# Gated recurrence, causal multi-head attention and squared-ReLU channel mixing over 4096 tokens

A Trainium2 kernel in raw Bass, and a series of changes to it. Each change is traced through the code, then its result is given.

The kernel runs three phases, with five-engine barriers between them and one stream of instructions per engine. The first phase pipelines eight chunks of 512 tokens over ten trips: `pe` runs the jobs of `FIRST` through four PSUM slots, `act` and `dve` read the slots, and `pool` computes the inverse deviations and some products. In the attention phase the four compute engines walk one static list, `ORDER`, of maxima, shifts, scores, value products and outputs, with scores in a ring of three PSUM banks and probabilities in three SBUF buffers. The last phase pipelines the chunks again for the projection, a normalization and the channel mix. Semaphore counts order every hand-over of a buffer between engines.

## The inputs

The reference program's inputs, by name, type and shape:

~~~text
L0_attn_a_x: float32 [1, 4096, 256]
L0_attn_a_Wi: float32 [256, 256]
L0_attn_a_bi: float32 [256]
L0_attn_a_Wf: float32 [256, 256]
L0_attn_a_bf: float32 [256]
L0_attn_a_Wo: float32 [256, 256]
L0_attn_a_bo: float32 [256]
L0_attn_a_Ws: float32 [256, 256]
L0_attn_a_bs: float32 [256]
L0_attn_a_gamma: float32 [256]
L0_attn_a_beta: float32 [256]
L0_attn_b_Wq: float32 [256, 256]
L0_attn_b_bq: float32 [256]
L0_attn_b_Wk: float32 [256, 256]
L0_attn_b_bk: float32 [256]
L0_attn_b_Wv: float32 [256, 256]
L0_attn_b_bv: float32 [256]
L0_attn_b_Wo: float32 [256, 256]
L0_attn_b_bo: float32 [256]
L0_ffn_W_r: float32 [256, 256]
L0_ffn_W_k: float32 [256, 256]
L0_ffn_W_v: float32 [256, 256]
L0_ffn_mu_r: float32 [256]
L0_ffn_mu_k: float32 [256]
~~~

## The kernel

This version passes the check below. Parts that the changes do not touch are left out, as marked.

~~~python
from contextlib import ExitStack
import numpy as np
import concourse.bass as bass
from concourse import mybir
F32 = mybir.dt.float32
BF16 = mybir.dt.bfloat16
ALU = mybir.AluOpType
ACT = mybir.ActivationFunctionType
AX = mybir.AxisListType
P = 128
TOKENS, DIM = 4096, 256
CHUNK = 512
CHUNKS = TOKENS // CHUNK
TT = CHUNK // P
CT = DIM // P
HEADS, HD = 16, 16
HG = 4
GROUPS = HEADS // HG
EPS = 1e-5
SCALE = HD ** -0.5
MASKED = -1e30
SLOT = CT * CHUNK
Q_PARTS = (0, 0, 1, 0, 2, 1)
K_PARTS = (0, 1, 0, 2, 0, 1)
SCORE_ROWS = HD * len(Q_PARTS)
MAX_ROWS = 3 * HG
STACK = SCORE_ROWS + MAX_ROWS
VW = HD + 1
SPAN = 1024
STEPS = [(g, c if g % 2 == 0 else CHUNKS - 1 - c) for g in range(GROUPS) for c in range(CHUNKS)]
def first_jobs():
    order = []
    for t in range(CHUNKS + 2):
        for name, c in (("yT", t - 1), ("r", t - 2), ("k", t - 2), ("x1T", t), ("kv", t - 2), ("f", t), ("i", t),
                        ("s", t), ("o", t), ("x3T", t - 2), ("x2T", t - 1), ("q", t - 2), ("kk", t - 2),
                        ("v", t - 2)):
            if 0 <= c < CHUNKS:
                order.append((name, c))
    return order
def last_jobs():
    order = []
    for t in range(CHUNKS + 2):
        for name, c in (("x4T", t - 1), ("aT", t), ("kv", t - 2), ("proj", t), ("r", t - 1), ("k", t - 1)):
            if 0 <= c < CHUNKS:
                order.append((name, c))
    return order
def attention_order():
    LEAD = 10
    spans = []
    for s, (g, c) in enumerate(STEPS):
        for qt in range(TT):
            for h in range(HG):
                keys = (c * TT + qt + 1) * P
                for a in range(0, keys, SPAN):
                    spans.append((s, qt, h, a, min(a + SPAN, keys)))
    upto = [sum(1 for x in spans if x[0] <= s) for s in range(len(STEPS))]
    order, done, shifts = [], 0, 0
    pending = []
    def run_maxima(target):
        nonlocal done
        while done < min(target, len(spans)):
            order.append(("max", *spans[done]))
            done += 1
            if done in upto:
                pending.append([upto.index(done), 2])
    def run_shifts(upto_step=None):
        nonlocal shifts
        while pending and (pending[0][1] <= 0 or (upto_step is not None and pending[0][0] <= upto_step)):
            order.append(("shift", pending.pop(0)[0]))
    run_maxima(upto[0])
    tiles = 0
    for s, (g, c) in enumerate(STEPS):
        run_shifts(s)
        n = TT * (c + 1)
        following = (upto[s + 1] - upto[s]) if s + 1 < len(STEPS) else 0
        for j in range(n):
            target = upto[s] + LEAD + following * (j + 1) // n
            target = min(target, upto[min(s + 2, len(STEPS) - 1)])
            half = done + max(0, target - done) // 2
            order += [("scores", s, j, tiles, h) for h in range(HG - 1)]
            run_maxima(half)
            if tiles:
                order.append(("pv", tiles - 1))
            order.append(("scores", s, j, tiles, HG - 1))
            run_maxima(target)
            if j == 1 and s:
                order.append(("out", s - 1))
            for x in pending:
                x[1] -= 1
            run_shifts()
            tiles += 1
    order.append(("pv", tiles - 1))
    order.append(("out", len(STEPS) - 1))
    return order
def build(nc, x, Wi, bi, Wf, bf, Wo_gate, bo_gate, Ws, bs, gamma, beta, WqT, bq, WkT, bk, WvT, bv, WoT, bo,
          WrT, WkfT, WvfT, mu_r, mu_k, out):
    with ExitStack() as ctx:
        def sb(name, shape, dt=F32):
            return ctx.enter_context(nc.sbuf_tensor(name, shape, dt))
        def sem(name):
            return ctx.enter_context(nc.semaphore(name))
# ... lines 102 to 105 left out
        COL = {n: k for k, n in enumerate(("f", "i", "s", "o", "aq", "ak", "mu_r", "mu_k", "om_r", "om_k"))}
        ident = sb("ident", [P, P])
        ident_b = sb("ident_b", [P, P], BF16)
        mask_b = sb("mask_b", [P, P], BF16)
        v_aug = sb("v_aug", [P, TOKENS // P, HEADS, VW])
        q_stack = sb("q_stack", [P, 3, HG, CHUNK], BF16)
        head_rows = sb("head_rows", [P, HG, CHUNK], BF16)
        stats = sb("stats", [P, TT, 6])
        mean_var = sb("mean_var", [P, 2, TT, 2])
# ... lines 115 to 121 left out
        BLK = TT * DIM
        arena = sb("arena", [P, 31 * BLK + 8])
        def blk(n, k=1):
            return arena[:, n * BLK:(n + k) * BLK]
        def tok(n):
            return blk(n).rearrange("p (t d) -> p t d", t=TT)
        def chan(n):
            return blk(n).rearrange("p (k t) -> p k t", k=CT)
# ... lines 130 to 141 left out
        WT = CHUNK + 1
        a_x2T = [arena[:, 27 * BLK + b * CT * WT:27 * BLK + (b + 1) * CT * WT].rearrange(
            "p (k t) -> p k t", k=CT) for b in range(2)]
        k_stack = blk(0, 16).bitcast(BF16).rearrange("p (b h t) -> p b h t", b=2, h=HG)
        probs = blk(16, 6).rearrange("p (b h t) -> p b h t", b=3, h=HG)
        oT = blk(22).rearrange("p (b t) -> p b t", b=2)
        attn = blk(23, 8).rearrange("p (t d) -> p t d", d=DIM)
        c_x = [tok(n) for n in (0, 1, 2, 3)]
        c_aT, c_xr, c_xk, c_k = (chan(n) for n in (4, 5, 6, 7))
        c_r, c_xn4 = tok(8), tok(9)
        c_x4T = [arena[:, 10 * BLK + b * CT * WT:10 * BLK + (b + 1) * CT * WT].rearrange(
            "p (k t) -> p k t", k=CT) for b in range(2)]
        psum = ctx.enter_context(nc.psum_tensor("psum", [P, 4 * SLOT], F32))
        def slot(n):
            return psum[:, n * SLOT:(n + 1) * SLOT]
        def slot_chan(n):
            return slot(n).rearrange("p (k t) -> p k t", k=CT)
        def slot_tok(n):
            return slot(n).rearrange("p (t d) -> p t d", t=TT)
        SCORE_RING = 3
        score_bank = [psum[:, 2 * SLOT + b * CHUNK:2 * SLOT + (b + 1) * CHUNK] for b in range(SCORE_RING)]
        pv_bank = psum[:, 2 * SLOT + 3 * CHUNK:4 * SLOT]
        q_dram = nc.dram_tensor("q_parts", (3, DIM, TOKENS), BF16, kind="Internal").ap()
        k_dram = nc.dram_tensor("k_parts", (3, DIM, TOKENS), BF16, kind="Internal").ap()
        x2_dram = nc.dram_tensor("x2_rows", (TOKENS, DIM), F32, kind="Internal").ap()
        gates_loaded, rest_loaded = sem("gates_loaded"), sem("rest_loaded")
        x_loaded = [sem(f"x_loaded{b}") for b in range(3)]
        consts_ready = sem("consts_ready")
        job_full = sem("job_full")
        z_ready, i_ready, rkv_ready = sem("z_ready"), sem("i_ready"), sem("rkv_ready")
        dve_step, pool_step = sem("dve_step"), sem("pool_step")
        stats_ready, rstd_ready = sem("stats_ready"), sem("rstd_ready")
        xn1_ready, x1T_ready = sem("xn1_ready"), sem("x1T_ready")
        f_ready, s_ready, o_ready = sem("f_ready"), sem("s_ready"), sem("o_ready")
        is_ready, h_ready, y_ready = sem("is_ready"), sem("h_ready"), sem("y_ready")
        x1_ready, xn2_ready, x2T_ready = sem("x1_ready"), sem("xn2_ready"), sem("x2T_ready")
        mix_ready, r_ready, relu_ready, k2_ready = (sem(n) for n in ("mix_ready", "r_ready", "relu_ready",
                                                                     "k2_ready"))
        x2_ready, x2_stored, xn3_ready, x3T_ready = (sem(n) for n in ("x2_ready", "x2_stored", "xn3_ready",
                                                                      "x3T_ready"))
# ... lines 182 to 188 left out
        span_reduced, attn_ready = sem("span_reduced"), sem("attn_ready")
        scored, exp_done, masked, pv_done = sem("scored"), sem("exp_done"), sem("masked"), sem("pv_done")
        shift_ready, shift_placed = sem("shift_ready"), sem("shift_placed")
        o_copied = sem("o_copied")
        c_loaded = [sem(f"c_loaded{b}") for b in range(4)]
        aT_ready, xn4_ready, x4T_ready = sem("aT_ready"), sem("xn4_ready"), sem("x4T_ready")
        c_mix, c_r_ready, c_relu, c_k2 = sem("c_mix"), sem("c_r_ready"), sem("c_relu"), sem("c_k2")
        c_out, stored = sem("c_out"), sem("stored")
        c_stats, c_rstd = sem("c_stats"), sem("c_rstd")
        c_full = sem("c_full")
        c_rkv, c_x3 = sem("c_rkv"), sem("c_x3")
        block = ctx.enter_context(nc.Block())
        FIRST, LAST, ORDER = first_jobs(), last_jobs(), attention_order()
        FIRST_N = {job: n for n, job in enumerate(FIRST)}
        LAST_N = {job: n for n, job in enumerate(LAST)}
        last_tile = []
        for g, c in STEPS:
            last_tile.append((last_tile[-1] if last_tile else 0) + TT * (c + 1))
        def barrier(eng, done):
            eng.drain().then_inc(done, 1)
            eng.wait_ge(done, 5)
        def rows(dram, c):
            return dram[c * CHUNK:(c + 1) * CHUNK, :].rearrange("(t p) d -> p t d", p=P)
        @block.sync
        def _(sp):
            def load_x(c):
                if c >= 3:
                    sp.wait_ge(x1_ready, c - 2)
                sp.dma_start(a_x[c % 3], rows(x, c)).then_inc(x_loaded[c % 3], 16)
            def vector(dst, v, s):
                sp.dma_start(cols[:, COL[dst], :], v.rearrange("(k p) -> p k", p=P),
                             allow_slow_non_contiguous=True).then_inc(s, 16)
            def matrix(dst, w, s):
                sp.dma_start(weights[dst][:], w.rearrange("(k p) e -> p k e", p=P)).then_inc(s, 16)
# ... lines 223 to 248 left out
            def load_k(g, b, c0, c1):
                for i, r in enumerate(K_PARTS):
                    src = k_dram[r, g * HG * HD:(g + 1) * HG * HD, c0 * CHUNK:c1 * CHUNK]
                    sp.dma_start(k_stack[HD * i:HD * (i + 1), g % 2, :, c0 * CHUNK:c1 * CHUNK],
                                 src.rearrange("(h d) t -> d h t", d=HD)).then_inc(k_loaded[b], 16)
                if g < 2:
                    for c in range(c0, c1):
                        sp.dma_start(k_stack[SCORE_ROWS:STACK, g % 2, :, c * CHUNK:(c + 1) * CHUNK],
                                     head_rows[SCORE_ROWS:STACK]).then_inc(k_loaded[b], 16)
            def load_q(s):
                g, c = STEPS[s]
                if s >= 3:
                    sp.wait_ge(scored, HG * last_tile[s - 3])
                for i, r in enumerate(Q_PARTS):
                    src = q_dram[r, g * HG * HD:(g + 1) * HG * HD, c * CHUNK:(c + 1) * CHUNK]
                    sp.dma_start(q_stack[HD * i:HD * (i + 1), s % 3],
                                 src.rearrange("(h d) t -> d h t", d=HD)).then_inc(q_loaded[s % 3], 16)
# ... lines 266 to 270 left out
            for s in range(len(STEPS)):
                if s % CHUNKS == 0 and s // CHUNKS + 1 < GROUPS:
                    if s:
                        sp.wait_ge(scored, HG * last_tile[s - 1])
                    load_k(s // CHUNKS + 1, 2 if s == 0 else (s // CHUNKS + 1) % 2, 0, CHUNKS)
                if s + 3 < len(STEPS):
                    load_q(s + 3)
            barrier(sp, phase_b_done)
            def load_c(c):
                if c >= 4:
                    sp.wait_ge(stored, 16 * (c - 3))
                sp.dma_start(c_x[c % 4], rows(x2_dram, c)).then_inc(c_loaded[c % 4], 16)
# ... lines 283 to 289 left out
            sp.wait_ge(stored, 16 * CHUNKS)
        @block.gpsimd
        def _(pool):
            steps = [0]
            def settle(ins):
                steps[0] += 1
                ins.then_inc(pool_step, 1)
                pool.wait_ge(pool_step, steps[0])
            lns = [0]
            def rstd_of(ready, done, first):
                n = lns[0]
                lns[0] += 1
                pool.wait_ge(ready, n - first + 1)
                settle(nc.gpsimd.tensor_scalar(var_eps[:, n % 2, :], mean_var[:, n % 2, :, 1], EPS, None, ALU.add))
                nc.gpsimd.tensor_tensor(rstd[:, n % 2, :], var_eps[:, n % 2, :], minus_half[:],
                                        ALU.pow).then_inc(done, 1)
            settle(nc.gpsimd.memset(minus_half[:], -0.5))
            rstd_of(stats_ready, rstd_ready, 0)
            ready = [0]
            def const(ins):
                ready[0] += 1
                ins.then_inc(consts_ready, 1)
                pool.wait_ge(consts_ready, ready[0])
            for m in (ident, ident_b):
                settle(nc.gpsimd.memset(m[:], 0.0))
                const(nc.gpsimd.affine_select(out=m[:], in_=m[:], compare_op=ALU.not_equal, fill=1.0, base=0,
                                              pattern=[[-1, P]], channel_multiplier=1))
            settle(nc.gpsimd.memset(mask_b[:], 0.0))
            const(nc.gpsimd.affine_select(out=mask_b[:], in_=mask_b[:], compare_op=ALU.is_ge, fill=MASKED, base=0,
                                          pattern=[[-1, P]], channel_multiplier=1))
            settle(nc.gpsimd.memset(a_x2T[0][:, :, 0:1], 0.0))
            hr = head_rows[SCORE_ROWS:STACK]
            settle(nc.gpsimd.memset(hr, 1.0))
            settle(nc.gpsimd.affine_select(out=hr, in_=hr, compare_op=ALU.is_ge, fill=0.0, base=0,
                                           pattern=[[-3, HG], [0, CHUNK]], channel_multiplier=1))
            const(nc.gpsimd.affine_select(out=hr, in_=hr, compare_op=ALU.is_ge, fill=0.0, base=2,
                                          pattern=[[3, HG], [0, CHUNK]], channel_multiplier=-1))
            const(nc.gpsimd.memset(v_aug[:], 1.0))
            for t in range(CHUNKS + 2):
                if 0 <= t - 1 < CHUNKS:
                    rstd_of(stats_ready, rstd_ready, 0)
                    rstd_of(stats_ready, rstd_ready, 0)
                if 0 <= t - 2 < CHUNKS:
                    rstd_of(stats_ready, rstd_ready, 0)
                if t < CHUNKS:
                    pool.wait_ge(s_ready, t + 1)
                    nc.gpsimd.tensor_tensor(a_i[:], a_i[:], a_s[:], ALU.mult).then_inc(is_ready, 1)
                    pool.wait_ge(h_ready, t + 1)
                    pool.wait_ge(o_ready, t + 1)
                    nc.gpsimd.tensor_tensor(a_o[:], a_o[:], a_h[t % 2], ALU.mult).then_inc(y_ready, 1)
                if 0 <= t - 2 < CHUNKS:
                    for n, (rest, parts) in enumerate(((a_qf, a_qp), (a_kf, a_kp))):
                        pool.wait_ge(part1_ready, 2 * (t - 2) + n + 1)
                        nc.gpsimd.tensor_tensor(parts[:, 2], rest, parts[:, 1],
                                                ALU.subtract).then_inc(part2_ready, 1)
                if t + 1 < CHUNKS:
                    rstd_of(stats_ready, rstd_ready, 0)
            first_lns = lns[0]
            barrier(pool, phase_a_done)
            for item in ORDER:
                if item[0] == "scores" and item[4] == HG - 1:
                    _, s, j, tile, _ = item
                    g, c = STEPS[s]
                    d = j - c * TT
                    if d >= 0:
                        pool.wait_ge(exp_done, HG * (tile + 1))
                        tri = probs[:, tile % 3, :, d * P:(d + 1) * P]
                        nc.gpsimd.affine_select(out=tri, in_=tri, compare_op=ALU.is_ge, fill=0.0, base=0,
                                                pattern=[[0, HG], [1, P]],
                                                channel_multiplier=-1).then_inc(masked, 1)
            barrier(pool, phase_b_done)
            const(nc.gpsimd.memset(c_x4T[0][:, :, 0:1], 0.0))
            for t in range(CHUNKS):
                rstd_of(c_stats, c_rstd, first_lns)
        @block.scalar
        def _(act):
            def take(name, c):
                n = FIRST_N[name, c]
                act.wait_ge(job_full, n + 1)
                return n % 4
            for t in range(CHUNKS + 2):
                a, b, c = t, t - 1, t - 2
                if 0 <= c < CHUNKS:
                    n = take("r", c)
                    if c:
                        act.wait_ge(x2_ready, c)
                    act.activation(a_r, slot_tok(n), ACT.Sigmoid).then_inc(r_ready, 1)
                    n = take("k", c)
                    act.activation(a_k, slot_chan(n), ACT.Relu).then_inc(relu_ready, 1)
                    act.wait_ge(relu_ready, c + 1)
                    act.activation(a_k, a_k, ACT.Square).then_inc(k2_ready, 1)
                if a < CHUNKS:
                    n = take("x1T", a)
                    act.activation(a_x1T, slot_chan(n), ACT.Copy).then_inc(x1T_ready, 1)
                    if a:
                        act.wait_ge(h_ready, a)
                    n = take("f", a)
                    act.wait_ge(gates_loaded, 16 * 8)
                    for k in range(CT):
                        ins = act.activation(a_f[:, k], slot_chan(n)[:, k], ACT.Sigmoid,
                                             bias=cols[:, COL["f"], k:k + 1])
                    ins.then_inc(f_ready, 1)
                    n = take("i", a)
# ... lines 393 to 409 left out
                if 0 <= b < CHUNKS:
# ... lines 411 to 413 left out
                    act.activation(a_x2T[(b + 1) % 2][:, :, 0:1], slot_chan(n)[:, :, CHUNK - 1:CHUNK], ACT.Copy)
                    act.activation(a_x2T[b % 2][:, :, 1:], slot_chan(n), ACT.Copy).then_inc(x2T_ready, 1)
                if 0 <= c < CHUNKS:
                    if c == 0:
                        act.wait_ge(rest_loaded, 16 * 15)
                    else:
                        act.wait_ge(parts_stored, 6 * 16 * c)
                    for m, (name, bias, full, parts) in enumerate((("q", "aq", a_qf, a_qp),
# ... lines 422 to 432 left out
            jobs = 0
            tiles = 0
            for item in ORDER:
                if item[0] == "max":
                    jobs += 1
                elif item[0] == "shift":
                    s = item[1]
                    act.wait_ge(m_full, jobs + 1)
                    src = slot(jobs % 2)[SCORE_ROWS:STACK, 0:CHUNK]
                    for h in range(HG):
                        ins = act.activation(q_stack[SCORE_ROWS:STACK, s % 3, h], src, ACT.Copy)
                    ins.then_inc(shift_placed, 1)
                    jobs += 1
                elif item[0] == "scores":
                    _, s, j, tile, h = item
                    g, c = STEPS[s]
                    q0 = max(0, j - c * TT) * P
                    act.wait_ge(scored, tiles + 1)
                    if h == 0 and tile >= 3:
                        act.wait_ge(pv_done, tile - 2)
                    act.activation(probs[:, tile % 3, h, q0:], score_bank[tiles % SCORE_RING][:, q0:],
                                   ACT.Exp, scale=SCALE).then_inc(exp_done, 1)
                    tiles += 1
                elif item[0] == "pv" and item[1] + 1 in last_tile:
                    s = last_tile.index(item[1] + 1)
                    act.wait_ge(pv_done, item[1] + 1)
                    act.activation(oT[:, s % 2], pv_bank, ACT.Copy).then_inc(o_copied, 1)
                elif item[0] == "out":
                    jobs += 1
            barrier(act, phase_b_done)
            def c_take(name, c):
                n = LAST_N[name, c]
                act.wait_ge(c_full, n + 1)
                return n % 4
            for t in range(CHUNKS + 2):
                b = t - 1
                if 0 <= b < CHUNKS:
                    n = c_take("x4T", b)
                    if b:
                        act.wait_ge(c_mix, b)
                    act.activation(c_x4T[(b + 1) % 2][:, :, 0:1], slot_chan(n)[:, :, CHUNK - 1:CHUNK], ACT.Copy)
                    act.activation(c_x4T[b % 2][:, :, 1:], slot_chan(n), ACT.Copy).then_inc(x4T_ready, 1)
                if t < CHUNKS:
                    n = c_take("aT", t)
                    act.activation(c_aT, slot_chan(n), ACT.Copy).then_inc(aT_ready, 1)
                if 0 <= b < CHUNKS:
                    n = c_take("r", b)
                    if b:
                        act.wait_ge(c_out, b)
                    act.activation(c_r, slot_tok(n), ACT.Sigmoid).then_inc(c_r_ready, 1)
                    n = c_take("k", b)
                    act.activation(c_k, slot_chan(n), ACT.Relu).then_inc(c_relu, 1)
                    act.wait_ge(c_relu, b + 1)
                    act.activation(c_k, c_k, ACT.Square).then_inc(c_k2, 1)
        @block.vector
        def _(dve):
            steps = [0]
            def settle(ins):
                steps[0] += 1
                ins.then_inc(dve_step, 1)
                dve.wait_ge(dve_step, steps[0])
            lns = [0]
            def normalize(dst, src, ready, done, first):
                n = lns[0]
                lns[0] += 1
                for k in range(TT):
                    ins = nc.vector.bn_stats(stats[:, k, :], src[:, k, :])
                settle(ins)
                for k in range(TT):
                    ins = nc.vector.bn_aggr(mean_var[:, n % 2, k, :], stats[:, k, :])
                ins.then_inc(ready, 1)
                dve.wait_ge(done, n - first + 1)
                for k in range(TT):
                    ins = nc.vector.tensor_scalar(dst[:, k, :], src[:, k, :], mean_var[:, n % 2, k, 0:1],
                                                  rstd[:, n % 2, k:k + 1], ALU.subtract, ALU.mult)
                return ins
            def take(name, c):
                n = FIRST_N[name, c]
                dve.wait_ge(job_full, n + 1)
                return n % 4
            def mix(x_shifted, xr, xk, ready):
                for dst, mu in ((xr, "mu_r"), (xk, "mu_k")):
                    for k in range(CT):
                        ins = nc.vector.tensor_scalar(dst[:, k], x_shifted[:, k, 1:], cols[:, COL[mu], k:k + 1],
                                                      None, ALU.mult)
                settle(ins)
                for dst, om in ((xr, "om_r"), (xk, "om_k")):
                    for k in range(CT):
                        ins = nc.vector.scalar_tensor_tensor(
                            out=dst[:, k], in0=x_shifted[:, k, 0:CHUNK], scalar=cols[:, COL[om], k:k + 1],
                            in1=dst[:, k], op0=ALU.mult, op1=ALU.add)
                ins.then_inc(ready, 1)
            def over_tokens(v):
                return v[:].rearrange("p (a d) -> p a d", a=1).to_broadcast([P, TT, DIM])
# ... lines 527 to 533 left out
            for t in range(CHUNKS + 2):
# ... lines 535 to 549 left out
                if 0 <= c < CHUNKS:
                    n = take("kv", c)
                    nc.vector.tensor_tensor(a_r, a_r, slot_tok(n), ALU.mult).then_inc(rkv_ready, 1)
                    dve.wait_ge(rkv_ready, c + 1)
                    x2 = a_x1[c % 2]
# ... lines 555 to 565 left out
                if 0 <= b < CHUNKS:
                    dve.wait_ge(x2T_ready, b + 1)
                    if b == 0:
                        dve.wait_ge(consts_ready, 5)
                    mix(a_x2T[b % 2], a_xr, a_xk, mix_ready)
                if 0 <= c < CHUNKS:
# ... lines 572 to 575 left out
                    if c == 0:
                        dve.wait_ge(consts_ready, 5)
                    nc.vector.tensor_tensor(
                        v_aug[:, c * TT:(c + 1) * TT, :, 0:HD],
# ... lines 580 to 590 left out
            for item in ORDER:
# ... lines 592 to 612 left out
                elif item[0] == "out":
# ... lines 614 to 618 left out
                    nc.vector.tensor_tensor(
# ... lines 620 to 622 left out
                        inv_sum[:, s % 2].rearrange("p t (h a) -> p t h a", a=1).to_broadcast([P, TT, HG, HD]),
                        ALU.mult).then_inc(attn_ready, 1)
                    jobs += 1
            barrier(dve, phase_b_done)
            def c_take(name, c):
                n = LAST_N[name, c]
                dve.wait_ge(c_full, n + 1)
                return n % 4
            for t in range(CHUNKS + 2):
                a, b, c = t, t - 1, t - 2
                if 0 <= b < CHUNKS:
                    dve.wait_ge(x4T_ready, b + 1)
                    if b == 0:
                        dve.wait_ge(consts_ready, 6)
                    mix(c_x4T[b % 2], c_xr, c_xk, c_mix)
                if 0 <= c < CHUNKS:
                    n = c_take("kv", c)
                    nc.vector.tensor_tensor(c_r, c_r, slot_tok(n), ALU.mult).then_inc(c_rkv, 1)
                    dve.wait_ge(c_rkv, c + 1)
                    nc.vector.tensor_tensor(c_x[c % 4], c_x[c % 4], c_r, ALU.add).then_inc(c_out, 1)
                if a < CHUNKS:
# ... lines 644 to 648 left out
                    dve.wait_ge(c_x3, a + 1)
                    normalize(c_xn4, x3, c_stats, c_rstd, first_lns).then_inc(xn4_ready, 1)
        @block.tensor
        def _(pe):
            FIRST_READ = {"yT": z_ready, "r": r_ready, "k": relu_ready, "x1T": x1T_ready, "kv": rkv_ready,
                          "f": f_ready, "i": i_ready, "s": s_ready, "o": o_ready, "x3T": x3T_ready,
                          "x2T": x2T_ready, "q": part0_ready, "kk": part0_ready, "v": v_ready}
            LAST_READ = {"x4T": x4T_ready, "aT": aT_ready, "kv": c_rkv, "proj": c_x3, "r": c_r_ready,
                         "k": c_relu}
            def claim(m, jobs, read):
                if m >= 4:
                    name, c = jobs[m - 4]
                    pe.wait_ge(read[name], {"q": 2 * c + 1, "kk": 2 * c + 2}.get(name, c + 1))
                return m % 4
            def to_channels(n, src):
                for k in range(CT):
                    for j in range(TT):
                        ins = nc.tensor.transpose(slot_chan(n)[:, k, j * P:(j + 1) * P],
                                                  src[:, j, k * P:(k + 1) * P], ident[:])
                return ins
            def channels_out(n, w, src):
                for e in range(CT):
                    for k in range(CT):
                        ins = nc.tensor.matmul(slot_chan(n)[:, e], w[:, k, e * P:(e + 1) * P], src[:, k],
                                               start=(k == 0), stop=(k == CT - 1))
                return ins
            def tokens_out(n, w, src):
                for j in range(TT):
                    for k in range(CT):
                        ins = nc.tensor.matmul(slot_tok(n)[:, j], src[:, k, j * P:(j + 1) * P], w[:, k],
                                               start=(k == 0), stop=(k == CT - 1))
                return ins
            pe.wait_ge(consts_ready, 3)
            for m, (name, c) in enumerate(FIRST):
                n = claim(m, FIRST, FIRST_READ)
# ... lines 684 to 699 left out
                elif name == "kv":
                    pe.wait_ge(k2_ready, c + 1)
                    ins = tokens_out(n, weights["v"], a_k)
                elif name in ("f", "i", "s", "o"):
# ... lines 704 to 726 left out
            def claim_m(read, value):
                if len(reads) >= 2:
                    pe.wait_ge(*reads[-2])
                reads.append((read, value))
                return (len(reads) - 1) % 2
            for item in ORDER:
                if item[0] == "max":
# ... lines 734 to 737 left out
                    if s != q_seen:
                        q_seen = s
                        pe.wait_ge(q_loaded[s % 3], 16 * len(Q_PARTS) * (s // 3 + 1))
                    if (g, c > 0) != k_seen:
                        k_seen = (g, c > 0)
                        if g == 0:
                            pe.wait_ge(k_loaded[c > 0], 16 * len(K_PARTS) + 16 * (CHUNKS - 1 if c > 0 else 1))
                        elif g == 1:
                            pe.wait_ge(k_loaded[2], 16 * len(K_PARTS) + 16 * CHUNKS)
                        else:
                            pe.wait_ge(k_loaded[g % 2], 16 * len(K_PARTS) * 2 + 16 * (CHUNKS - 1 if g % 2 else 1))
                    for a in range(k0, k1, CHUNK):
                        b = min(a + CHUNK, k1)
                        ends = b == (c * TT + qt + 1) * P
                        ins = nc.tensor.matmul(slot(n)[:, a - k0:b - k0],
                                               q_stack[0:SCORE_ROWS, s % 3, h, qt * P:(qt + 1) * P],
                                               k_stack[0:SCORE_ROWS, g % 2, h, a:b], start=True, stop=not ends)
                        if ends:
                            ins = nc.tensor.matmul(slot(n)[:, b - P - k0:b - k0], ident_b[:], mask_b[:],
                                                   start=False, stop=True)
                    ins.then_inc(m_full, 1)
                elif item[0] == "shift":
                    s = item[1]
                    n = claim_m(shift_placed, s + 1)
                    pe.wait_ge(shift_ready, s + 1)
                    for qt in range(TT):
                        ins = nc.tensor.matmul(
                            slot(n)[SCORE_ROWS:STACK, qt * P:(qt + 1) * P],
                            shift_parts[:, s % 2, qt * HG:(qt + 1) * HG, :].rearrange("p h r -> p (h r)"),
                            ident_b[:], start=True, stop=True)
                    ins.then_inc(m_full, 1)
                elif item[0] == "scores":
                    _, s, j, tile, h = item
                    g, c = STEPS[s]
                    q0 = max(0, j - c * TT) * P
                    if j == 0 and h == 0:
                        pe.wait_ge(shift_placed, s + 1)
                    if scores >= SCORE_RING:
                        pe.wait_ge(exp_done, scores - SCORE_RING + 1)
                    nc.tensor.matmul(score_bank[scores % SCORE_RING][:, q0:],
                                     k_stack[0:STACK, g % 2, h, j * P:(j + 1) * P],
                                     q_stack[0:STACK, s % 3, h, q0:], start=True, stop=True).then_inc(scored, 1)
                    scores += 1
                elif item[0] == "pv":
                    tile = item[1]
                    s = next(k for k, e in enumerate(last_tile) if tile < e)
                    g, c = STEPS[s]
                    j = tile - (last_tile[s] - TT * (c + 1))
                    d = j - c * TT
                    if d >= 0:
                        pe.wait_ge(masked, s * TT + d + 1)
                    else:
                        pe.wait_ge(exp_done, HG * (tile + 1))
                    if j == 0:
                        if s == 0:
                            pe.wait_ge(pv_cleared, 1)
                        else:
                            pe.wait_ge(o_copied, s)
                    q0 = max(0, d) * P
                    for h in range(HG):
                        ins = nc.tensor.matmul(pv_bank[32 * h:32 * h + VW, q0:], v_aug[:, j, g * HG + h, :],
                                               probs[:, tile % 3, h, q0:], start=(j == 0),
                                               stop=(j == TT * (c + 1) - 1))
                    ins.then_inc(pv_done, 1)
                elif item[0] == "out":
                    s = item[1]
                    n = claim_m(attn_ready, s + 1)
                    pe.wait_ge(o_copied, s + 1)
                    for qt in range(TT):
                        ins = nc.tensor.transpose(slot(n)[:, qt * P:(qt + 1) * P],
                                                  oT[:, s % 2, qt * P:(qt + 1) * P], ident[:])
                    ins.then_inc(m_full, 1)
            barrier(pe, phase_b_done)
            for m, (name, c) in enumerate(LAST):
# ... lines 812 to 817 left out
                elif name == "kv":
                    pe.wait_ge(c_k2, c + 1)
                    ins = tokens_out(n, weights["v"], c_k)
                elif name == "proj":
# ... lines 822 to 829 left out
_INS = ["x", "Wi", "bi", "Wf", "bf", "Wo_gate", "bo_gate", "Ws", "bs", "gamma", "beta", "WqT", "bq", "WkT", "bk",
        "WvT", "bv", "WoT", "bo", "WrT", "WkfT", "WvfT", "mu_r", "mu_k"]
def kernel(L0_attn_a_x, L0_attn_a_Wi, L0_attn_a_bi, L0_attn_a_Wf, L0_attn_a_bf, L0_attn_a_Wo, L0_attn_a_bo,
# ... lines 833 to 843 left out
    for name, a in zip(_INS, given):
        a = np.ascontiguousarray(a)
        arrays[f"in_{name}"] = a
        args.append(nc.dram_tensor(f"in_{name}", a.shape, mybir.dt.from_np(a.dtype), kind="ExternalInput").ap())
    out = nc.dram_tensor("out", (TOKENS, DIM), F32, kind="ExternalOutput").ap()
# ... lines 849 to 852 left out
~~~

## The check

Each version is built for the chip and then run in the instruction-level simulator with its race detector on. The run must end, and the outputs must be finite and agree with the reference within bounds. A version can fail by a data race (a PSUM bank conflict among them), a semaphore race, a deadlock, NaN or inf, wrong values, a read of memory that it has not written, or a refusal by the build. The simulator fills memory that was never written with NaN and refuses most reads of bytes that still belong to an earlier tile.

## Change 1, to the kernel above

~~~diff
--- before.py
+++ after.py
@@ -358,9 +358,13 @@
                                                 pattern=[[0, HG], [1, P]],
                                                 channel_multiplier=-1).then_inc(masked, 1)
             barrier(pool, phase_b_done)
-            const(nc.gpsimd.memset(c_x4T[0][:, :, 0:1], 0.0))
-            for t in range(CHUNKS):
-                rstd_of(c_stats, c_rstd, first_lns)
+            nc.gpsimd.memset(c_x4T[0][:, :, 0:1], 0.0).then_inc(consts_ready, 1)
+            for t in range(CHUNKS + 2):
+                if t < CHUNKS:
+                    rstd_of(c_stats, c_rstd, first_lns)
+                if 0 <= t - 1 < CHUNKS:
+                    pool.wait_ge(c_relu, t)
+                    nc.gpsimd.tensor_tensor(c_k[:], c_k[:], c_k[:], ALU.mult).then_inc(c_k2, 1)
         @block.scalar
         def _(act):
             def take(name, c):
~~~

In the last phase the change has `pool` multiply `c_k` by itself after `c_relu` and increment `c_k2`, leaves the code of `act` as printed, and issues the `c_x4T[0]` memset without a wait by `pool`. Two things are to be checked: whether `mix` reads column 0 of `c_x4T[0]` only after that memset, and whether `c_k` holds relu squared exactly once when `tokens_out` reads it.

During setup `const` is called five times, and `pool` waits after each call, so `consts_ready` stands at 5 when the last phase begins. The memset carries `.then_inc(consts_ready, 1)` and makes it 6 on completion. `dve` has `dve.wait_ge(consts_ready, 6)` before its first `mix` of that phase, `pool` itself never reads the column, and `act` first overwrites it at `b = 1`, behind `act.wait_ge(c_mix, b)`. The column is safe.

For chunk `b`, `act` writes Relu into `c_k`, raises `c_relu` to `b + 1`, waits for that value and squares `c_k` in place. `pool`, on trip `t = b + 1`, waits for `c_relu` at `t`, which is the same value, and multiplies `c_k` in place. At chunk 0 both are released by `c_relu` at 1 and neither awaits the other, so the read by `pool` is unordered against the write of `ACT.Square`.

`c_k2` also rises twice per chunk while `pe.wait_ge(c_k2, c + 1)` counts one. Any increment that lets that wait pass comes from the pair already in conflict, so the race on `c_k` stands first.

Verdict: it fails with a data race.

Result: the version failed with a data race.

~~~text
RaceCondition: Single-core race (core 0)
READ(arena) without proper synchronization with prior op WRITE(arena) which is Activation instruction #2671, but this READ is only synchronized with Activation instructions through #2670.
Prior Instruction I-6777 : ACT Activation wait:S[c_relu]>=1 out=[dt.float32@arena_set+7168:[[31752, 128], [1, 1024]]] in=[dt.float32@arena_set+7168:[[31752, 128], [1, 1024]], 0, 1, 0] func=ActivationFunctionType.Square  update:S[c_k2]++1
Current Instruction I-966 :  PL TensorTensor wait:S[c_relu]>=1 out=[dt.float32@arena_set+7168:[[31752, 128], [1, 1024]]] in=[dt.float32@arena_set+7168:[[31752, 128], [1, 1024]], dt.float32@arena_set+7168:[[31752, 128], [1, 1024]]] op=AluOpType.mult  update:S[c_k2]++1
~~~

## Change 2, to the kernel above

~~~diff
--- before.py
+++ after.py
@@ -27,7 +27,7 @@
 STACK = SCORE_ROWS + MAX_ROWS
 VW = HD + 1
 SPAN = 1024
-STEPS = [(g, c if g % 2 == 0 else CHUNKS - 1 - c) for g in range(GROUPS) for c in range(CHUNKS)]
+STEPS = [(g, c) for g in range(GROUPS) for c in range(CHUNKS)]
 def first_jobs():
     order = []
     for t in range(CHUNKS + 2):
@@ -75,14 +75,13 @@
         following = (upto[s + 1] - upto[s]) if s + 1 < len(STEPS) else 0
         for j in range(n):
             target = upto[s] + LEAD + following * (j + 1) // n
-            target = min(target, upto[min(s + 2, len(STEPS) - 1)])
-            half = done + max(0, target - done) // 2
-            order += [("scores", s, j, tiles, h) for h in range(HG - 1)]
-            run_maxima(half)
+            order.append(("scores", s, j, tiles, 0))
+            half = done + max(0, (target - done)) // 2
+            run_maxima(min(half, upto[min(s + 2, len(STEPS) - 1)]))
+            order.append(("scores", s, j, tiles, 1))
             if tiles:
                 order.append(("pv", tiles - 1))
-            order.append(("scores", s, j, tiles, HG - 1))
-            run_maxima(target)
+            run_maxima(min(target, upto[min(s + 2, len(STEPS) - 1)]))
             if j == 1 and s:
                 order.append(("out", s - 1))
             for x in pending:
@@ -330,6 +329,8 @@
                     rstd_of(stats_ready, rstd_ready, 0)
                     rstd_of(stats_ready, rstd_ready, 0)
                 if 0 <= t - 2 < CHUNKS:
+                    pool.wait_ge(relu_ready, t - 1)
+                    nc.gpsimd.tensor_tensor(a_k[:], a_k[:], a_k[:], ALU.mult).then_inc(k2_ready, 1)
                     rstd_of(stats_ready, rstd_ready, 0)
                 if t < CHUNKS:
                     pool.wait_ge(s_ready, t + 1)
@@ -347,7 +348,7 @@
             first_lns = lns[0]
             barrier(pool, phase_a_done)
             for item in ORDER:
-                if item[0] == "scores" and item[4] == HG - 1:
+                if item[0] == "scores" and item[4] == 1:
                     _, s, j, tile, _ = item
                     g, c = STEPS[s]
                     d = j - c * TT
@@ -358,9 +359,13 @@
                                                 pattern=[[0, HG], [1, P]],
                                                 channel_multiplier=-1).then_inc(masked, 1)
             barrier(pool, phase_b_done)
-            const(nc.gpsimd.memset(c_x4T[0][:, :, 0:1], 0.0))
-            for t in range(CHUNKS):
-                rstd_of(c_stats, c_rstd, first_lns)
+            nc.gpsimd.memset(c_x4T[0][:, :, 0:1], 0.0).then_inc(consts_ready, 1)
+            for t in range(CHUNKS + 2):
+                if t < CHUNKS:
+                    rstd_of(c_stats, c_rstd, first_lns)
+                if 0 <= t - 1 < CHUNKS:
+                    pool.wait_ge(c_relu, t)
+                    nc.gpsimd.tensor_tensor(c_k[:], c_k[:], c_k[:], ALU.mult).then_inc(c_k2, 1)
         @block.scalar
         def _(act):
             def take(name, c):
@@ -376,8 +381,6 @@
                     act.activation(a_r, slot_tok(n), ACT.Sigmoid).then_inc(r_ready, 1)
                     n = take("k", c)
                     act.activation(a_k, slot_chan(n), ACT.Relu).then_inc(relu_ready, 1)
-                    act.wait_ge(relu_ready, c + 1)
-                    act.activation(a_k, a_k, ACT.Square).then_inc(k2_ready, 1)
                 if a < CHUNKS:
                     n = take("x1T", a)
                     act.activation(a_x1T, slot_chan(n), ACT.Copy).then_inc(x1T_ready, 1)
@@ -444,15 +447,16 @@
                     ins.then_inc(shift_placed, 1)
                     jobs += 1
                 elif item[0] == "scores":
-                    _, s, j, tile, h = item
+                    _, s, j, tile, half = item
                     g, c = STEPS[s]
                     q0 = max(0, j - c * TT) * P
-                    act.wait_ge(scored, tiles + 1)
-                    if h == 0 and tile >= 3:
-                        act.wait_ge(pv_done, tile - 2)
-                    act.activation(probs[:, tile % 3, h, q0:], score_bank[tiles % SCORE_RING][:, q0:],
-                                   ACT.Exp, scale=SCALE).then_inc(exp_done, 1)
-                    tiles += 1
+                    for h in range(half * 2, half * 2 + 2):
+                        act.wait_ge(scored, tiles + 1)
+                        if h == 0 and tile >= 3:
+                            act.wait_ge(pv_done, tile - 2)
+                        act.activation(probs[:, tile % 3, h, q0:], score_bank[tiles % SCORE_RING][:, q0:],
+                                       ACT.Exp, scale=SCALE).then_inc(exp_done, 1)
+                        tiles += 1
                 elif item[0] == "pv" and item[1] + 1 in last_tile:
                     s = last_tile.index(item[1] + 1)
                     act.wait_ge(pv_done, item[1] + 1)
@@ -482,8 +486,6 @@
                     act.activation(c_r, slot_tok(n), ACT.Sigmoid).then_inc(c_r_ready, 1)
                     n = c_take("k", b)
                     act.activation(c_k, slot_chan(n), ACT.Relu).then_inc(c_relu, 1)
-                    act.wait_ge(c_relu, b + 1)
-                    act.activation(c_k, c_k, ACT.Square).then_inc(c_k2, 1)
         @block.vector
         def _(dve):
             steps = [0]
@@ -767,17 +769,19 @@
                             ident_b[:], start=True, stop=True)
                     ins.then_inc(m_full, 1)
                 elif item[0] == "scores":
-                    _, s, j, tile, h = item
+                    _, s, j, tile, half = item
                     g, c = STEPS[s]
                     q0 = max(0, j - c * TT) * P
-                    if j == 0 and h == 0:
+                    if j == 0 and half == 0:
                         pe.wait_ge(shift_placed, s + 1)
-                    if scores >= SCORE_RING:
-                        pe.wait_ge(exp_done, scores - SCORE_RING + 1)
-                    nc.tensor.matmul(score_bank[scores % SCORE_RING][:, q0:],
-                                     k_stack[0:STACK, g % 2, h, j * P:(j + 1) * P],
-                                     q_stack[0:STACK, s % 3, h, q0:], start=True, stop=True).then_inc(scored, 1)
-                    scores += 1
+                    for h in range(half * 2, half * 2 + 2):
+                        if scores >= SCORE_RING:
+                            pe.wait_ge(exp_done, scores - SCORE_RING + 1)
+                        ins = nc.tensor.matmul(score_bank[scores % SCORE_RING][:, q0:],
+                                               k_stack[0:STACK, g % 2, h, j * P:(j + 1) * P],
+                                               q_stack[0:STACK, s % 3, h, q0:], start=True, stop=True)
+                        ins.then_inc(scored, 1)
+                        scores += 1
                 elif item[0] == "pv":
                     tile = item[1]
                     s = next(k for k, e in enumerate(last_tile) if tile < e)
~~~

The change runs every group's chunks in ascending order, issues scores as two-head halves, and moves the squaring of `a_k` and `c_k` from `act` to `pool`. Two things are to be checked: whether all engines derive the same heads and the same `scored` and `exp_done` counts from `ORDER`, and whether the waits of `pool` on `relu_ready` and `c_relu` fit between its `rstd_of` calls without a cycle.

`attention_order` lists entries 0 and 1 per tile, and `pe` and `act` both run `for h in range(half * 2, half * 2 + 2)`. Together the entries cover heads 0 to 3, with four increments of `scored` and of `exp_done` per tile. `pool` acts on `item[4] == 1`, once per tile with `d >= 0`, and awaits `HG * (tile + 1)`. On `pe`, head 3 of tile T needs the Exp of head 0, from the earlier entry. That Exp needs `pv` of T-3, listed after the scores of T-2. `pv` of T-1 needs Exps or a mask listed before it. These waits never point forward in `ORDER`.

In the first phase `pool` waits for `relu_ready` at `t - 1`, which is chunk `c = t - 2`. `FIRST` lists `r` and `k` of that chunk ahead of its `kv`, the job that awaits `k2_ready`; the two preceding `rstd_of` calls are for chunk `t - 1`, whose `yT` also stands ahead. In the last phase `rstd_of` for chunk `t` precedes the wait for `c_relu` at `t`, and `kv` of `t - 2` awaits the product of the previous trip. No cycle forms, and each chunk is squared once. The `c_x4T[0]` memset still makes the sixth increment of `consts_ready`, which `dve` awaits, and the `k_loaded` waits of groups 1 to 3 depend on `g` alone, so ascending order needs no new one.

Verdict: it passes the check.

Result: the version passed the check.

## Change 3, on top of change 2

~~~diff
--- before.py
+++ after.py
@@ -27,7 +27,7 @@
 STACK = SCORE_ROWS + MAX_ROWS
 VW = HD + 1
 SPAN = 1024
-STEPS = [(g, c) for g in range(GROUPS) for c in range(CHUNKS)]
+STEPS = [(g, c if g % 2 == 0 else CHUNKS - 1 - c) for g in range(GROUPS) for c in range(CHUNKS)]
 def first_jobs():
     order = []
     for t in range(CHUNKS + 2):
@@ -359,7 +359,7 @@
                                                 pattern=[[0, HG], [1, P]],
                                                 channel_multiplier=-1).then_inc(masked, 1)
             barrier(pool, phase_b_done)
-            nc.gpsimd.memset(c_x4T[0][:, :, 0:1], 0.0).then_inc(consts_ready, 1)
+            const(nc.gpsimd.memset(c_x4T[0][:, :, 0:1], 0.0))
             for t in range(CHUNKS + 2):
                 if t < CHUNKS:
                     rstd_of(c_stats, c_rstd, first_lns)
~~~

The change restores the alternating chunk direction in `STEPS`, keeping the two-head score entries, and has `pool` wait for the `c_x4T[0]` memset through `const`. Two things are to be checked: whether the `k_loaded` and `q_loaded` waits cover every read of `k_stack` and `q_stack` in that order, and whether the count that `const` awaits on `consts_ready` equals the increments made by then.

Only odd groups change, and now run chunks 7 down to 0. Group 1 starts with keys up to 4096; `pe` awaits `k_loaded[2]` at 96 + 128 = 224, exactly the six parts and eight head-row copies of `load_k(1, 2, 0, 8)`. Group 3 awaits `k_loaded[1]` at 192 + 112 = 304, the 208 awaited for group 0 plus the 96 of its own load. That load first awaits all scores of step 15. A group holds 144 tiles in either direction, so this is `scored` at 1152, and the maxima of a step stand ahead of its scores on `pe`.

`load_q(s)` awaits, from step 3 on, the scores of step `s - 3` and adds 96 to `q_loaded[s % 3]`; `pe` awaits `96 * (s // 3 + 1)`. Maxima are capped at `s + 2`, whose load awaits no scores later than those of step `s - 1`, already listed. Reads are covered and no cycle arises.

`const` was called five times in setup, so its list holds 5. The sixth call sets 6, the memset makes the sixth increment of `consts_ready`, and `mix` also awaits 6. The awaited count is the count made.

Verdict: it passes the check.

Result: the version passed the check.
